# Gated cross-attention block with shared and top-4 routed expert feed-forward

A Trainium2 kernel in raw Bass, and a series of changes to it. Each change is traced through the code, then its result is given.

`gated_block` runs gated cross-attention over 16 batches of 128 tokens and keeps the residual rows in `y_all` and the normalised rows in `yn_dram`. `experts` then works through six chunks of a shared expert, four before and two after the routed experts. The DVE ranks the top-4 choices, the Pool queue scatters rows into `xs_dram` by expert, and the PE, ACT and DVE process 79 tiles of 128 rows with double-buffered tiles. Weights are split by the Pool engine (the first chunk's upper part by ACT) into an upper and a lower part in two halves of `w_split`, and their products use three terms. All engines are ordered by hand-counted semaphores such as `w_lo_done`, `tile_done`, `d_done`, `acc_done` and `added`.

## The inputs

The reference program's inputs, by name, type and shape:

~~~text
x: float32 [16, 128, 512]
ctx_2048: float32 [16, 128, 512]
g_xattn: float32 [1]
g_ffn: float32 [1]
L0_ffn_w_router: float32 [512, 16]
L0_ffn_w_gate: float32 [16, 512, 256]
L0_ffn_w_up: float32 [16, 512, 256]
L0_ffn_w_down: float32 [16, 256, 512]
L0_ffn_w_sh_gate: float32 [512, 1408]
L0_ffn_w_sh_up: float32 [512, 1408]
L0_ffn_w_sh_down: float32 [1408, 512]
L0_ffn_w_sh_expert_gate: float32 [512, 1]
~~~

## The kernel

This version passes the check below. Parts that the changes do not touch are left out, as marked.

~~~python
from contextlib import ExitStack
import concourse.bass as bass
from concourse import mybir
F32 = mybir.dt.float32
F32R = mybir.dt.float32r
U32 = mybir.dt.uint32
I32 = mybir.dt.int32
ALU = mybir.AluOpType
ACT = mybir.ActivationFunctionType
AX_X = mybir.AxisListType.X
P = 128
class Group:
    def __init__(self, q, r):
        self.q, self.r, self.g = q, r, 4 * r + q
    def known(self):
        return isinstance(self.r, int)
    def at_least(self, n):
        return not self.known() or self.g >= n
    def before(self, n):
        return not self.known() or self.g < n
class Chunk:
    BEFORE_EXPERTS = 4
    def __init__(self, n, ex):
# ... lines 24 to 28 left out
        self.at = 0 if n == 0 else (n - 1) * ex.FE + ex.HALF
    def unit(self, t):
        return 4 * self.n + t
    def tile(self, t, f):
        return t if self.tiles == 1 else 2 * self.unit(t) - 4 + f
    def slot(self, t, f):
        return t % 2 if self.tiles == 1 else f
    def last_tile(self):
        return self.tile(self.ex.NT - 1, self.tiles - 1)
    def piece(self, tile, i):
        at = i * self.ex.PIECE
        return tile[:, at:at + (self.ex.KC * self.width if i < 2 else self.tiles * self.ex.D)]
class Experts:
    TERMS = ((0, 0), (1, 0), (0, 1))
    PIECE = 1024
# ... lines 44 to 57 left out
    def half(self, j, a):
        at = (2 * j + a) * 3 * self.PIECE
        return self.w_split[:, at:at + 3 * self.PIECE]
    def load_chunk(self, eng, c, landed):
        cols = slice(c.at, c.at + c.width)
        for i in range(2):
            eng.dma_start(c.piece(self.w_raw, i).rearrange("p (k f) -> p k f", k=self.KC),
                          self.ws[i][:, cols].rearrange("(k p) f -> p k f", p=P)).then_inc(landed, 16)
        eng.dma_start(c.piece(self.w_raw, 2).rearrange("p (k d) -> p k d", d=self.D),
                      self.ws[2][cols, :].rearrange("(k p) d -> p k d", p=P)).then_inc(landed, 16)
# ... lines 68 to 85 left out
def gated_block(nc, x, ctx_in, g_xattn, g_ffn, w_router, w_gate, w_up, w_down, ws_gate, ws_up, ws_down, w_eg, out):
    B, TOK, D = x.shape
    NE, _, FE = w_gate.shape
    FS = ws_gate.shape[1]
    HEADS = 8
    HD = TOK // HEADS
    HG = 4
    GR = HG * HD
    NG = B * HEADS // HG
    KC = D // P
    SCALE = float(HD) ** -0.5
    EPS = 1e-5
    PAD = 96
    TOP = 4
    NCOL = NE + 1
    assert TOK == P and D == 512 and KC == 4 and HG * 32 == P and NG == 32 and FE == 256 and TOP == KC
    with ExitStack() as whole:
        def sem(name):
            return whole.enter_context(nc.semaphore(name))
        def held(stack, name, shape, dt=F32):
            return stack.enter_context(nc.sbuf_tensor(name, shape, dt))
# ... lines 107 to 117 left out
        score_ps = whole.enter_context(nc.psum_tensor("score_ps", [P, 2, 2, D], F32))
# ... lines 119 to 121 left out
        ps = lambda name, shape, dt=F32: attn.enter_context(nc.psum_tensor(name, shape, dt))
# ... lines 123 to 161 left out
        halves = {n: nc.dram_tensor(f"{n}_dram", (B, HEADS, HD, D), F32, kind="Internal").ap()
                  for n in ("q_hi", "q_lo", "k_hi", "k_lo")}
        yn_dram = nc.dram_tensor("yn_dram", (B, TOK, D), F32, kind="Internal").ap()
# ... lines 165 to 190 left out
        def batch_back(s):
            return 2 * s.r - 1 if s.q == 0 else 2 * s.r
        def batch_late(s):
            return 2 * s.r - 1 if s.q == 1 else 2 * s.r
        def has_back(s):
            return s.q % 2 == 0 and s.at_least(2)
        def has_late(s):
            return s.q % 2 == 1 and s.at_least(3)
        def prepared(s):
            return s.q % 2 == 0 and s.before(NG - 4)
# ... lines 201 to 208 left out
        def fix_rows(eng, stack, i):
            if stack is q_stack:
                eng.memset(stack[i][0:PAD, :, :].bitcast(F32), 0.0).then_inc(fixed_rows[i], 1)
            else:
                eng.memset(stack[i][0:PAD + 2, :, :].bitcast(F32), -1.0).then_inc(fixed_rows[i], 1)
        block = attn.enter_context(nc.Block())
        @block.sync
        def _(sp):
            def load_rows(b, j, waits):
                if waits:
                    sp.wait_ge(xn_done, b - 1)
                    sp.wait_ge(k_lo_done, b - 1)
                sp.dma_start(x_in[j], x[b]).then_inc(x_loaded[j], 16)
                sp.dma_start(k_in[j], ctx_in[b]).then_inc(k_loaded[j], 16)
# ... lines 223 to 228 left out
            def load_values(j, b, half):
                sp.dma_start(v_rows[j][:, :], ctx_in[b][half * GR:(half + 1) * GR, :]).then_inc(v_loaded[j], 16)
# ... lines 231 to 236 left out
            def half_of_pair(i):
                return i // 2
            def store_max_rows(i, g):
                sp.wait_ge(mhi_done, g + 1)
                sp.dma_start(q_stack[i][PAD:PAD + 1, :, :].bitcast(F32), max_hi[:, :].bitcast(F32)).then_inc(max_rows[i], 16)
                sp.wait_ge(mlo_done, g + 1)
                sp.dma_start(q_stack[i][PAD + 1:PAD + 2, :, :].bitcast(F32), max_lo[:, :].bitcast(F32)).then_inc(max_rows[i], 16)
# ... lines 244 to 255 left out
            def keep_y(b, j):
                sp.wait_ge(yn_done, b + 1)
                sp.dma_start(y_all[:, bass.ds(b * D, D)], x_res[j][:, :]).then_inc(y_kept[j], 16)
                sp.dma_start(yn_dram[b], yn[:, :]).then_inc(yn_stored, 16)
            def slot(s):
# ... lines 261 to 287 left out
        def _(pool):
            def lower_keys(b, j):
                pool.wait_ge(k_hi_done, b + 1)
                pool.tensor_tensor(k_lo[j], in_chunks(k_in[j]), k_hi[j].bitcast(F32), ALU.subtract).then_inc(k_lo_done, 1)
            def deviation(b, j):
                pool.wait_ge(ve_done, b + 1)
                pool.tensor_tensor(rstd[j][:, :], var_eps[j][:, :], expo[:, :], ALU.pow).then_inc(rstd_done, 1)
            def prepare(b, j, n):
# ... lines 296 to 301 left out
                pool.tensor_scalar(flat(xn[j]), x_in[j], mean_var[j][:, 0:1], rstd[j][:, 0:1],
                                   ALU.subtract, ALU.mult).then_inc(xn_done, 1)
                lower_queries(b, j)
            def lower_queries(b, j):
                pool.wait_ge(q_hi_done, b + 1)
                pool.tensor_tensor(q_lo[j], xn[j][:, :, :], q_hi[j].bitcast(F32), ALU.subtract).then_inc(q_lo_done, 1)
# ... lines 308 to 326 left out
            def reciprocal_deviation(b):
                pool.wait_ge(ve2_done, b + 1)
                pool.tensor_tensor(rstd2[:, :], var_eps2[:, :], expo[:, :], ALU.pow).then_inc(rstd2_done, 1)
            def split_yn(b):
                at = bass.ds(b * TOK, TOK)
                pool.wait_ge(ynhi_done, b + 1)
                pool.tensor_tensor(yn_t[:, 1, :, at], yn32[:, :, :], yn_t[:, 0, :, at].bitcast(F32),
                                   ALU.subtract).then_inc(ynlo_done, 1)
# ... lines 335 to 341 left out
            for i in range(3):
                pool.wait_ge(ex.w_hi_done, i + 1)
                pool.tensor_tensor(first_chunk.piece(ex.half(0, 1), i), first_chunk.piece(w_raw, i),
                                   first_chunk.piece(ex.half(0, 0), i).bitcast(F32), ALU.subtract).then_inc(ex.w_lo_done, 1)
            reciprocal_deviation(B - 1)
            split_yn(B - 1)
# ... lines 348 to 394 left out
            def upper_weights(i):
                act.activation(first_chunk.piece(ex.half(0, 0), i), first_chunk.piece(w_raw, i),
                               ACT.Copy).then_inc(ex.w_hi_done, 1)
# ... lines 398 to 404 left out
        def _(dve):
            def statistics(j, n):
                dve.wait_ge(x_loaded[j], 16 * n + 16)
                dve.bn_stats(bn[:, j, :], x_in[j]).then_inc(bn_done, 1)
            def first_variance(b, j):
                dve.bn_aggr(mean_var[j][:, :], bn[:, j, :]).then_inc(mv_done, 1)
                dve.wait_ge(mv_done, b + 1)
                dve.tensor_scalar(var_eps[j][:, :], mean_var[j][:, 1:2], EPS, None, ALU.add).then_inc(ve_done, 1)
            fix_rows(dve, q_stack, 1)
            for j in range(2):
# ... lines 415 to 418 left out
                dve.tensor_scalar(flat(xn[j]), x_in[j], mean_var[j][:, 0:1], rstd[j][:, 0:1],
                                  ALU.subtract, ALU.mult).then_inc(xn_done, 1)
                dve.wait_ge(q_hi_done, j + 1)
                dve.tensor_tensor(q_lo[j], xn[j][:, :, :], q_hi[j].bitcast(F32), ALU.subtract).then_inc(q_lo_done, 1)
# ... lines 423 to 426 left out
            dve.wait_ge(s_tanh, 1)
            def unit(q, g, u):
                n = 8 * g + u
                dve.wait_ge(sa_done, n + 1)
                if u == 0 and not (isinstance(g, int) and g < 2):
                    dve.wait_ge(vm_done, g - 1)
                dve.tensor_reduce(maxima[q % 2][:, 2 * u:2 * u + 2], sa_ps[:, u % 2, :, :], AX_X, ALU.max).then_inc(max_done, 1)
# ... lines 434 to 445 left out
            def normalise(q, g, b):
# ... lines 447 to 453 left out
                dve.tensor_tensor(dst, view[:, :, :, 0:HD], recip[:, :, :, :].to_broadcast([P, KC, HG, HD]),
                                  ALU.mult).then_inc(norm_done, 1)
            def residual(b, j, n):
                dve.wait_ge(back_done, b + 1)
                dve.wait_ge(res_loaded[j], 16 * n + 16)
                dve.scalar_tensor_tensor(out=x_res[j][:, :], in0=m_ps[:, :], scalar=tanh_g[:, 0:1], in1=x_res[j][:, :],
                                         op0=ALU.mult, op1=ALU.add).then_inc(y_done, 1)
                dve.wait_ge(y_done, b + 1)
                dve.bn_stats(bn2[:, :], x_res[j][:, :]).then_inc(bn2_done, 1)
            def variance(b):
                dve.bn_aggr(mean_var2[:, :], bn2[:, :]).then_inc(mv2_done, 1)
                dve.wait_ge(mv2_done, b + 1)
                dve.tensor_scalar(var_eps2[:, :], mean_var2[:, 1:2], EPS, None, ALU.add).then_inc(ve2_done, 1)
            def normed(b, j):
                dve.wait_ge(rstd2_done, b + 1)
# ... lines 469 to 471 left out
                dve.tensor_scalar(yn[:, :], x_res[j][:, :], mean_var2[:, 0:1], rstd2[:, 0:1],
                                  ALU.subtract, ALU.mult).then_inc(yn_done, 1)
            def upper_half(b):
                dve.wait_ge(yn32_done, b + 1)
                dve.tensor_scalar(yn_t[:, 0, :, bass.ds(b * TOK, TOK)], yn32[:, :, :], 1.0, None, ALU.mult).then_inc(ynhi_done, 1)
            def batch_of_previous(s):
                return 2 * s.r + (s.q + 1) // 2 - 1
# ... lines 479 to 530 left out
        def _(pe):
# ... lines 532 to 583 left out
            ORDER = (("TSTSTSTSV", "TSTSOTSTSV", "TSTSMTSTSV", "TSTSBTSTSV"),
# ... lines 585 to 636 left out
            by_values(3, NG - 1, KC - 1)
            pe.wait_ge(ex.w_lo_done, 1)
            pe.wait_ge(ynlo_done, 8)
            pe.wait_ge(max_done, 8 * NG)
            ex.first_products(pe, first_chunk, 0, 0, 0)
            pe.wait_ge(yn32_done, B - 1)
            outputs_t(NG - 1)
            pe.wait_ge(ex.w_lo_done, 2)
            ex.first_products(pe, first_chunk, 0, 0, 1)
            pe.wait_ge(norm_done, NG)
# ... lines 647 to 653 left out
def experts(nc, whole, sem, ex, y_all, yn_dram, ident, w_r, tanh_g, out):
    B, TOK, D = out.shape
    NE, FE, KC, SPAN, NT, HALF = ex.NE, ex.FE, ex.KC, ex.SPAN, ex.NT, ex.HALF
    TT = SPAN // TOK
    TOP = 4
    NCOL = NE + 1
    NSH = ex.FS // FE
    NTILE = B * TOP + NE - 1
    ROWS = NTILE * P
    FIRST = Chunk.BEFORE_EXPERTS
    BUFFER = 6 * ex.PIECE
    assert HALF == P and NSH == 5 and FE == 2 * P and NT == 4 and TT == 4 and TOK == P and B == NE
    stack = whole.enter_context(ExitStack())
    def held(at, name, shape, dt=F32):
        return at.enter_context(nc.sbuf_tensor(name, shape, dt))
    sb = lambda name, shape, dt=F32: held(stack, name, shape, dt)
    ps = lambda name, shape, dt=F32: stack.enter_context(nc.psum_tensor(name, shape, dt))
    w_raw, w_split, g_ps, u_ps = ex.w_raw, ex.w_split, ex.g_ps, ex.u_ps
    RING = 10
    with ExitStack() as place:
        hit = held(place, "hit", [P, TOP, NE * B])
        part = held(place, "part", [P, TOP, NE * B])
        logits_t = held(place, "logits_t", [P, SPAN])
        logits = held(place, "logits", [P, B, NCOL])
        ids = held(place, "ids", [P, NE, B])
        bound = held(place, "bound", [P, NE, 16])
        restart = held(place, "restart", [P, NE * B])
        before = held(place, "before", [P, P])
        ones = held(place, "ones", [P, P])
# ... lines 683 to 709 left out
    number = sb("number", [P, 1])
    row2 = sb("row2", [P, 2])
    zero = sb("zero", [P, D])
    d_ps = [ps(f"d_ps{i}", [P, D]) for i in range(4)]
    xs_dram = nc.dram_tensor("xs_dram", (ROWS, D), F32, kind="Internal").ap()
    res_dram = nc.dram_tensor("res_dram", (ROWS, D), F32, kind="Internal").ap()
    w_loaded, w_fetched, w_hi_done, w_lo_done, g_done, u_done = ex.w_loaded, ex.w_fetched, ex.w_hi_done, ex.w_lo_done, ex.g_done, ex.u_done
    s_const, s_route, s_routed, s_etop, s_thg = (sem(n) for n in ("s_fconst", "s_route", "s_routed", "s_etop", "s_thg"))
    th_done, gated_done, hid_done, h_hi_done, h_lo_done = (sem(n) for n in ("th_done", "gated_done", "hid_done", "h_hi_done", "h_lo_done"))
    d_done, acc_done = sem("d_done"), sem("acc_done")
    router_done, logits_t_done, turned, logits_done = sem("router_done"), sem("logits_t_done"), sem("turned"), sem("logits_done")
    mask_done, ranked, rank_kept, pos_done = sem("mask_done"), sem("ranked"), sem("rank_kept"), sem("pos_done")
    row2_done, row2_turned, tables_done = sem("row2_done"), sem("row2_turned"), sem("tables_done")
    s_zero, cleared = sem("s_zero"), sem("cleared")
    staged = [sem(f"staged{i}") for i in range(4)]
    scattered = [sem(f"scattered{i}") for i in range(4)]
    x_loaded = [sem(f"xs_loaded{i}") for i in range(2)]
    res_stored = [sem(f"res_stored{i}") for i in range(2)]
    xt_done, xhi_done, xlo_done = sem("xt_done"), sem("xhi_done"), sem("xlo_done")
    gu_done, eth_done, egated_done, ehid_done = sem("gu_done"), sem("eth_done"), sem("egated_done"), sem("ehid_done")
    ht_done, hthi_done, htlo_done = sem("ht_done"), sem("hthi_done"), sem("htlo_done")
    tile_done, res_done, w_free = sem("tile_done"), sem("res_done"), sem("w_free")
    gathered = [sem(f"gathered{i}") for i in range(RING)]
    added = sem("added")
    out_stored = sem("out_stored")
    shared = [Chunk(n, ex) for n in range(1 + NSH)]
    early, late = shared[:FIRST], shared[FIRST:]
    ADDED = (1, 2, 2, 2, 2, 2, 2, 3)
    TILES_A = early[-1].last_tile() + 1
    UNITS_A = NT * FIRST
# ... lines 740 to 742 left out
    def tiles_in_turn(eng, one):
        for i in range(2):
            one(i, i)
        with eng.Fori(1, (NTILE - 3) // 2) as r:
            for j in range(2):
                one(2 * r + j, j)
        for i in range(NTILE - 3, NTILE):
            one(i, i % 2)
    def first_two(i):
        return isinstance(i, int) and i < 2
    def ahead(i):
        return not isinstance(i, int) or i + 2 < NTILE
    block = whole.enter_context(nc.Block())
    @block.sync
    def _(sp):
        sp.wait_ge(w_lo_done, 3 * early[1].order)
        ex.load_chunk(sp, early[1], w_loaded)
        sp.wait_ge(s_zero, 1)
        sp.dma_start(xs_dram.rearrange("(p r) d -> p r d", p=P),
                     zero[:, :].rearrange("p (o d) -> p o d", o=1).to_broadcast([P, NTILE, D])).then_inc(cleared, 16)
        sp.wait_ge(w_lo_done, 3 * early[2].order)
        ex.load_chunk(sp, early[2], w_loaded)
        sp.wait_ge(w_lo_done, 3 * early[3].order)
        ex.load_chunk(sp, early[3], w_loaded)
        sp.wait_ge(pos_done, 1)
        for b in range(B):
            if b >= 4:
                sp.wait_ge(scattered[b % 4], 64 * (b // 4))
            sp.dma_start(stage[b % 4][:, :], yn_dram[b]).then_inc(staged[b % 4], 16)
        for j in range(4):
            sp.wait_ge(scattered[j], 64 * (B // 4))
        def load_rows(i, j):
            sp.dma_start(x_rows[j][:, :], xs_dram[bass.ds(i * P, P), :]).then_inc(x_loaded[j], 16)
        def store_rows(i, j):
            sp.wait_ge(res_done, i + 1)
            sp.dma_start(res_dram[bass.ds(i * P, P), :], res[j][:, :]).then_inc(res_stored[j], 16)
        def tile(i, j):
            if ahead(i):
                sp.wait_ge(xt_done, i + 1)
                load_rows(i + 2, j)
            if not (isinstance(i, int) and i == 0):
                store_rows(i - 1, 1 - j)
        for i in range(2):
            load_rows(i, i)
        tiles_in_turn(sp, tile)
        store_rows(NTILE - 1, (NTILE - 1) % 2)
        rows = out.rearrange("b p d -> p b d")
        for t in range(NT - 1):
            sp.wait_ge(acc_done, 4 * (NT * NSH + t) + 4)
            sp.dma_start(rows[:, t * TT:(t + 1) * TT, :],
                         y_all[:, t * TT * D:(t + 1) * TT * D].rearrange("p (b d) -> p b d", b=TT)).then_inc(out_stored, 16)
        for b in range(B - TT, B):
            sp.wait_ge(acc_done, NT * NT * NSH + b + 1)
            sp.dma_start(out[b], y_all[:, b * D:(b + 1) * D]).then_inc(out_stored, 16)
        sp.wait_ge(out_stored, 16 * (NT - 1 + TT))
    @block.gpsimd
    def _(pool):
        def split(order):
            if order < FIRST:
                pool.wait_ge(w_loaded, 48 * order + 48)
            else:
                pool.wait_ge(w_fetched, 48 * (order - FIRST) + 48)
            for i in range(3):
                raw = w_raw[:, i * ex.PIECE:(i + 1) * ex.PIECE]
                hi, lo = (ex.half(order % 2, a)[:, i * ex.PIECE:(i + 1) * ex.PIECE] for a in range(2))
                pool.tensor_copy(hi, raw).then_inc(w_hi_done, 1)
                pool.wait_ge(w_hi_done, 3 * order + i + 1)
                pool.tensor_tensor(lo, raw, hi.bitcast(F32), ALU.subtract).then_inc(w_lo_done, 1)
        def load(order):
            pool.wait_ge(w_lo_done, 3 * order)
            if order < FIRST + NE:
                ex.load_expert(pool, order - FIRST, w_fetched)
            else:
                ex.load_chunk(pool, late[order - FIRST - NE], w_fetched)
        def scatter(b):
            pool.wait_ge(staged[b % 4], 16 * (b // 4) + 16)
            for k in range(TOP):
                n = k * B + b
                pool.indirect_dma_start(out=xs_dram[:, :], out_offset=bass.IndirectOffsetOnAxis(ap=pos[:, n:n + 1], axis=0),
                                        in_=stage[b % 4][:, :], in_offset=None,
                                        bounds_check=ROWS - 1).then_inc(scattered[b % 4], 16)
        def gather(b):
            for k in range(TOP):
                n, i = k * B + b, (4 * b + k) % RING
                if 4 * b + k >= RING:
                    pool.wait_ge(added, 4 * b + k - RING + 1)
                pool.indirect_dma_start(out=ring[i][:, :], out_offset=None, in_=res_dram[:, :],
                                        in_offset=bass.IndirectOffsetOnAxis(ap=pos[:, n:n + 1], axis=0),
                                        bounds_check=ROWS - 1).then_inc(gathered[i], 16)
        pool.memset(zero[:, :], 0.0).then_inc(s_zero, 1)
        pool.iota(ids[:, :, :], pattern=[[1, NE], [0, B]], base=0, channel_multiplier=0,
# ... lines 834 to 838 left out
        pool.memset(ones[:, :], 1.0).then_inc(s_const, 1)
        pool.memset(restart[:, :], 1.0).then_inc(s_const, 1)
        pool.memset(sign[:, :], 1.0).then_inc(s_const, 1)
        pool.wait_ge(s_const, 6)
        pool.memset(restart[:, :].rearrange("p (e b) -> p e b", b=B)[:, :, 0:1], 0.0).then_inc(s_const, 1)
        pool.memset(sign[:, :].rearrange("p (e o) -> p e o", o=2)[:, :, 1:2], -1.0).then_inc(s_const, 1)
        pool.memset(bound[:, :, 0:1], -1.0).then_inc(s_const, 1)
        pool.affine_select(out=before[:, :], in_=ones[:, :], compare_op=ALU.is_gt, fill=0.0,
                           base=0, pattern=[[1, P]], channel_multiplier=-1).then_inc(s_const, 1)
        def scatter_beside(n, units):
            for x in units:
                pool.wait_ge(g_done, 2 * x - 3)
                for b in range(n, n + 2):
                    scatter(b)
                n += 2
        split(1)
        pool.wait_ge(d_done, 16)
        split(2)
        pool.wait_ge(pos_done, 1)
        pool.wait_ge(cleared, 16)
        scatter_beside(0, (6, 7))
        pool.wait_ge(d_done, 16 * 2)
        split(3)
        load(4)
        scatter_beside(4, (8, 9, 10, 11))
        pool.wait_ge(d_done, 16 * 3)
        split(4)
        load(5)
        scatter_beside(12, (12, 13))
        pool.wait_ge(d_done, 16 * 4)
        split(5)
        pool.wait_ge(tables_done, 1)
        for e in range(2, NE + 1):
            load(FIRST + e)
            past = pool.value_load(ends[0:1, e - 2:e - 1], min_val=1, max_val=NTILE + 1)
            pool.wait_ge(tile_done, past)
            pool.sem_inc(w_free, 1)
            pool.wait_ge(w_free, e - 1)
            split(FIRST + e)
        load(FIRST + NE + 1)
        for j in range(2):
            pool.wait_ge(res_stored[j], 16 * ((NTILE + 1 - j) // 2))
        for b in range(4):
            gather(b)
# ... lines 883 to 886 left out
    def _(act):
        def hidden(c):
            for t in range(NT):
                for f in range(c.tiles):
                    y, i, x = c.tile(t, f), c.slot(t, f), c.unit(t)
                    act.wait_ge(g_done, y + 1)
                    if y >= 2:
                        act.wait_ge(hid_done, y - 1)
# ... lines 895 to 908 left out
        def upper_rows(i, j):
            act.wait_ge(xt_done, i + 1)
            if not first_two(i):
                act.wait_ge(gu_done, i - 1)
            act.activation(x_split[j][:, 0, :, :].rearrange("p k t -> p (k t)"), xt_ps[j], ACT.Copy).then_inc(xhi_done, 1)
        def result(i, j):
            act.wait_ge(tile_done, i + 2)
            if not first_two(i):
                act.wait_ge(res_stored[j], 16 * ((i - j) // 2) if isinstance(i, int) else 16 * half_of(i, j))
            act.activation(res[j][:, :], o_ps[j][:, :], ACT.Copy).then_inc(res_done, 1)
        def half_of(i, j):
            return pair[0] - (1 if j == 1 else 0)
        def tile(i, j):
            act.wait_ge(gu_done, i + 1)
            if not first_two(i):
                act.wait_ge(ehid_done, i - 1)
            act.activation(e_th[j], gu_ps[j][:, 0:FE], ACT.Tanh, scale=0.5).then_inc(eth_done, 1)
            if not (isinstance(i, int) and i == 0):
                result(i - 1, 1 - j)
            if ahead(i):
                upper_rows(i + 2, j)
            act.wait_ge(ht_done, i + 1)
            if not first_two(i):
                act.wait_ge(tile_done, i)
            act.activation(h_rows[j][:, 0, :, :].rearrange("p f t -> p (f t)"), ht_ps[j], ACT.Copy).then_inc(hthi_done, 1)
# ... lines 934 to 946 left out
        result(NTILE - 1, (NTILE - 1) % 2)
        act.wait_ge(ehid_done, NTILE)
        for c in late:
            hidden(c)
    @block.vector
    def _(dve):
        n_steps = [0]
        def step(ins):
            ins.then_inc(s_routed, 1)
            n_steps[0] += 1
            dve.wait_ge(s_routed, n_steps[0])
        def keep_logits():
            dve.wait_ge(turned, 1)
            dve.tensor_copy(logits[:, :, :].rearrange("p (t i) e -> p i t e", t=NT),
                            g_ps[0].rearrange("p (i t e) -> p i t e", i=TT, t=NT)[:, :, :, 0:NCOL]).then_inc(logits_done, 1)
        def gate():
            dve.wait_ge(s_thg, 1)
            step(dve.tensor_scalar(th_gate[:, :], th_gate[:, :], 0.5, 0.5, ALU.mult, ALU.add))
            step(dve.tensor_scalar(col[:, :], th_gate[:, :], tanh_g[:, 1:2], None, ALU.mult))
# ... lines 966 to 973 left out
        def places():
# ... lines 975 to 978 left out
            step(dve.tensor_copy(top_f[:, :, :], top_i[:, :, 0:TOP]))
        def weights():
            dve.wait_ge(s_etop, 1)
            step(dve.tensor_reduce(e_sum[:, :, :].rearrange("p b o -> p (b o)"), e_top[:, :, :], AX_X, ALU.add))
# ... lines 983 to 985 left out
        def chosen():
# ... lines 987 to 993 left out
            for k in range(2):
                dve.tensor_tensor(part[:, k, :], hit[:, 2 * k, :], hit[:, 2 * k + 1, :], ALU.add).then_inc(s_routed, 1)
            n_steps[0] += 2
            dve.wait_ge(s_routed, n_steps[0])
            dve.tensor_tensor(part[:, 2, :], part[:, 0, :], part[:, 1, :], ALU.add).then_inc(mask_done, 1)
        def ranks():
            dve.wait_ge(ranked, 1)
            total, within = d_ps[3][:, 0:NE * B], d_ps[3][:, NE * B:2 * NE * B]
            step(dve.tensor_tensor_scan(upto[:, :], restart[:, :], total, 0.0, ALU.mult, ALU.add))
            step(dve.tensor_tensor(part[:, 0, :], upto[:, :], total, ALU.subtract))
            dve.tensor_tensor(part[:, 1, :], part[:, 0, :], within, ALU.add).then_inc(rank_kept, 1)
        def positions():
            dve.wait_ge(rank_kept, 1)
# ... lines 1007 to 1013 left out
            step(dve.scalar_tensor_tensor(out=part[:, 2, :].rearrange("p (e b) -> p e b", b=B),
                                          in0=start[:, :].rearrange("p (e o) -> p e o", o=1).to_broadcast([P, NE, B]),
                                          scalar=float(P), in1=part[:, 1, :].rearrange("p (e b) -> p e b", b=B),
                                          op0=ALU.mult, op1=ALU.add))
            for k in range(TOP):
                dve.tensor_tensor(hit[:, k, :], hit[:, k, :], part[:, 2, :], ALU.mult).then_inc(s_routed, 1)
            n_steps[0] += TOP
            dve.wait_ge(s_routed, n_steps[0])
            step(dve.tensor_reduce(upto[:, 0:TOP * B].rearrange("p (k b) -> p k b", b=B),
                                   hit[:, :, :].rearrange("p k (e b) -> p k b e", b=B), AX_X, ALU.add))
            dve.tensor_copy(pos[:, :], upto[:, 0:TOP * B]).then_inc(pos_done, 1)
        def tile_tables():
            tiles, end, past, odd = few
            step(dve.tensor_scalar(past[:, :], end[:, :], number[:, 0:1], None, ALU.is_le))
            step(dve.tensor_tensor(odd[:, :], past[:, :], sign[:, :], ALU.mult))
            step(dve.tensor_reduce(row2[:, 0:1], past[:, 0:NE - 1], AX_X, ALU.add))
            step(dve.tensor_reduce(row2[:, 1:2], odd[:, 0:NE - 1], AX_X, ALU.add))
            step(dve.tensor_scalar(row2[:, 0:1], row2[:, 0:1], 3.0, float(3 * FIRST + 2), ALU.mult, ALU.add))
            step(dve.tensor_scalar(row2[:, 1:2], row2[:, 1:2], float(BUFFER if FIRST % 2 == 0 else -BUFFER),
                                   float(0 if FIRST % 2 == 0 else BUFFER), ALU.mult, ALU.add))
            dve.tensor_scalar(ends[:, :], end[:, :], 1.0, None, ALU.add).then_inc(row2_done, 1)
        def keep_tables():
            dve.wait_ge(row2_turned, 1)
            dve.tensor_copy(tables[0:1, :], d_ps[3][0:1, 0:2 * P]).then_inc(tables_done, 1)
        def accumulate(c, t):
            x = c.unit(t)
            for i in range(TT):
                dve.wait_ge(d_done, 4 * x + i + 1)
                if x >= 4:
                    dve.wait_ge(acc_done, 4 * x + i - 15)
                b, since = t * TT + i, x - UNITS_A
                if 0 <= since and b < sum(ADDED[:since + 1]):
                    dve.wait_ge(added, 4 * b + 4)
                y_b = y_all[:, b * D:(b + 1) * D]
                dve.scalar_tensor_tensor(out=y_b, in0=d_ps[i][:, :], scalar=col[:, b:b + 1],
                                         in1=y_b, op0=ALU.mult, op1=ALU.add).then_inc(acc_done, 1)
        def add_rows(b, x):
            dve.wait_ge(acc_done, 4 * x)
            y_b = y_all[:, b * D:(b + 1) * D]
            for k in range(TOP):
                i = (4 * b + k) % RING
                dve.wait_ge(gathered[i], 16 * ((4 * b + k) // RING) + 16)
                if k:
                    dve.wait_ge(added, 4 * b + k)
                dve.scalar_tensor_tensor(out=y_b, in0=ring[i][:, :], scalar=w_top[:, b, k:k + 1], in1=y_b,
                                         op0=ALU.mult, op1=ALU.add).then_inc(added, 1)
        def hidden(c, t):
            for f in range(c.tiles):
                y, i = c.tile(t, f), c.slot(t, f)
                dve.wait_ge(th_done, y + 1)
                dve.scalar_tensor_tensor(out=th[i][:, :], in0=th[i][:, :], scalar=1.0, in1=g_ps[i],
                                         op0=ALU.add, op1=ALU.mult).then_inc(gated_done, 1)
                dve.wait_ge(gated_done, y + 1)
                dve.wait_ge(u_done, y + 1)
                if y >= 2:
                    dve.wait_ge(h_hi_done, y - 1)
                dve.scalar_tensor_tensor(out=hid[i][:, :], in0=th[i][:, :], scalar=0.5, in1=u_ps[i],
                                         op0=ALU.mult, op1=ALU.mult).then_inc(hid_done, 1)
        def lower_hidden(c, t):
            for f in range(c.tiles):
                y, i = c.tile(t, f), c.slot(t, f)
# ... lines 1075 to 1077 left out
        def routing(n, t):
            if (n, t) == (0, 1):
                largest()
            elif (n, t) == (0, 2):
                places()
            elif (n, t) == (0, 3):
                weights()
                chosen()
            elif (n, t) == (1, 1):
                positions()
                tile_tables()
        def chunk(c, before):
            for t in range(NT):
                hidden(c, t)
                if c.n == 0 and t == 1:
                    keep_logits()
                    gate()
                if c.n == 1 and t == 1:
                    ranks()
                if c.n == 2 and t == 0:
                    keep_tables()
                lower_hidden(c, t)
                if t:
                    accumulate(c, t - 1)
                elif before:
                    accumulate(before, NT - 1)
                routing(c.n, t)
                u = NT * (c.n - FIRST) + t
                if u >= 0:
                    for b in range(sum(ADDED[:u]), sum(ADDED[:u + 1])):
                        add_rows(b, c.unit(t))
        def lower_rows(i, j):
            dve.wait_ge(xhi_done, i + 1)
            dve.tensor_tensor(x_split[j][:, 1, :, :].rearrange("p k t -> p (k t)"), xt_ps[j],
                              x_split[j][:, 0, :, :].rearrange("p k t -> p (k t)").bitcast(F32), ALU.subtract).then_inc(xlo_done, 1)
        def tile(i, j):
            dve.wait_ge(eth_done, i + 1)
            dve.scalar_tensor_tensor(out=e_th[j], in0=e_th[j], scalar=1.0, in1=gu_ps[j][:, 0:FE],
                                     op0=ALU.add, op1=ALU.mult).then_inc(egated_done, 1)
            dve.wait_ge(egated_done, i + 1)
            if not first_two(i):
                dve.wait_ge(ht_done, i - 1)
            dve.scalar_tensor_tensor(out=e_hid[j], in0=e_th[j], scalar=0.5, in1=gu_ps[j][:, FE:2 * FE],
                                     op0=ALU.mult, op1=ALU.mult).then_inc(ehid_done, 1)
            if ahead(i):
                lower_rows(i + 2, j)
            dve.wait_ge(hthi_done, i + 1)
            dve.tensor_tensor(h_rows[j][:, 1, :, :].rearrange("p f t -> p (f t)"), ht_ps[j],
                              h_rows[j][:, 0, :, :].rearrange("p f t -> p (f t)").bitcast(F32), ALU.subtract).then_inc(htlo_done, 1)
# ... lines 1127 to 1136 left out
    def _(pe):
        def first_products(c, t, f):
            y = c.tile(t, f)
            if t == 0 and f == 0:
                pe.wait_ge(w_lo_done, 3 * c.order + 2)
            if y >= 2:
                pe.wait_ge(hid_done, y - 1)
# ... lines 1144 to 1147 left out
        def router():
            for n, (a, k) in enumerate((a, k) for a in range(2) for k in range(KC)):
                for t in range(NT):
                    mm = pe.matmul(d_ps[3][32 * t:32 * t + 32, :], w_r[:, k, :],
                                   ex.yn_t[:, a, k, t * SPAN:(t + 1) * SPAN].bitcast(F32), start=(n == 0), stop=(n == 2 * KC - 1))
            mm.then_inc(router_done, 1)
# ... lines 1154 to 1158 left out
                mm = pe.transpose(g_ps[0][:, i * P:(i + 1) * P], logits_t[:, i * P:(i + 1) * P], ident[:, :])
            mm.then_inc(turned, 1)
        def rank():
            pe.wait_ge(mask_done, 1)
            pe.wait_ge(acc_done, 4 * shared[1].unit(0))
            pe.matmul(d_ps[3][:, 0:NE * B], ones[:, :], part[:, 2, :], start=True, stop=True)
            pe.matmul(d_ps[3][:, NE * B:2 * NE * B], before[:, :], part[:, 2, :], start=True, stop=True).then_inc(ranked, 1)
        def turn_row2():
            pe.wait_ge(row2_done, 1)
            pe.wait_ge(acc_done, 4 * shared[1].unit(3))
            for i in range(2):
                mm = pe.matmul(d_ps[3][0:1, i * P:(i + 1) * P], row2[:, i:i + 1], ident[:, :], start=True, stop=True)
            mm.then_inc(row2_turned, 1)
        def down(c, t):
            x = c.unit(t)
            if t == 0:
                pe.wait_ge(w_lo_done, 3 * c.order + 3)
            pe.wait_ge(h_lo_done, c.tile(t, c.tiles - 1) + 1)
            for i in range(TT):
                if x == 0 and i == 2:
                    turn_logits()
                if x == shared[1].unit(0) and i == 3:
                    pe.wait_ge(rank_kept, 1)
                if x == shared[1].unit(3) and i == 3:
                    pe.wait_ge(tables_done, 1)
                if x >= 1:
                    pe.wait_ge(acc_done, 4 * x + i - 3)
                if c is late[0] and t == 0:
                    pe.wait_ge(res_done, NTILE)
                    pe.wait_ge(htlo_done, NTILE)
                n = 0
                for f in range(c.tiles):
                    for a, b in ex.TERMS:
                        w = c.piece(ex.half(c.j, b), 2).rearrange("p (k d) -> p k d", d=D)
                        mm = pe.matmul(d_ps[i][:, :], h_split[t % 2][:, a, f, i * P:(i + 1) * P], w[:, f, :],
                                       start=(n == 0), stop=(n == 3 * c.tiles - 1))
                        n += 1
                mm.then_inc(d_done, 1)
        def chunk(c, before):
            for t in range(NT):
                for f in range(c.tiles):
                    if not (c.n == 0 and t < 2) and not (c is late[0] and t == 0 and f == 0):
                        first_products(c, t, f)
                    if c.n == 1 and t == 1 and f == 0:
                        rank()
                    if c.n == 2 and t == 0 and f == 0:
                        turn_row2()
                if t:
                    down(c, t - 1)
                elif before:
                    down(before, NT - 1)
        def turn_rows(i, j):
            pe.wait_ge(x_loaded[j], 16 * (i // 2) + 16 if isinstance(i, int) else 16 * pair[0] + 32)
            if first_two(i):
                pe.wait_ge(hid_done, TILES_A)
            else:
                pe.wait_ge(xlo_done, i - 1)
            for k in range(KC):
                mm = pe.transpose(xt_ps[j][:, k * P:(k + 1) * P], x_rows[j][:, k * P:(k + 1) * P], ident[:, :])
            mm.then_inc(xt_done, 1)
        def up(i, j):
            need = pe.value_load(tables[0:1, bass.ds(i, 1)], min_val=3 * FIRST + 2, max_val=3 * (FIRST + NE))
            at = pe.value_load(tables[0:1, bass.ds(i + P, 1)], min_val=0, max_val=BUFFER)
            pe.wait_ge(w_lo_done, need)
            pe.wait_ge(xlo_done, i + 1)
            if not first_two(i):
                pe.wait_ge(ehid_done, i - 1)
            n = 0
            for k in range(KC):
                for a, b in ex.TERMS:
                    mm = pe.matmul(gu_ps[j], x_split[j][:, b, k, :], w_split[:, bass.ds(at + (a * 3 * ex.PIECE + k * 2 * FE), 2 * FE)],
                                   start=(n == 0), stop=(n == 3 * KC - 1))
                    n += 1
            mm.then_inc(gu_done, 1)
        def turn_hidden(i, j):
            pe.wait_ge(ehid_done, i + 1)
            if first_two(i):
                pe.wait_ge(acc_done, 4 * UNITS_A)
            else:
                pe.wait_ge(htlo_done, i - 1)
            for f in range(2):
                mm = pe.transpose(ht_ps[j][:, f * P:(f + 1) * P], e_hid[j][:, f * P:(f + 1) * P], ident[:, :])
            mm.then_inc(ht_done, 1)
        def down_rows(i, j):
            need = pe.value_load(tables[0:1, bass.ds(i, 1)], min_val=3 * FIRST + 2, max_val=3 * (FIRST + NE))
            at = pe.value_load(tables[0:1, bass.ds(i + P, 1)], min_val=0, max_val=BUFFER)
            pe.wait_ge(w_lo_done, need + 1)
            pe.wait_ge(htlo_done, i + 1)
            if not first_two(i):
                pe.wait_ge(res_done, i - 1)
            n = 0
            for f in range(2):
                for a, b in ex.TERMS:
                    mm = pe.matmul(o_ps[j][:, :], h_rows[j][:, a, f, :], w_split[:, bass.ds(at + (b * 3 * ex.PIECE + 2 * ex.PIECE + f * D), D)],
                                   start=(n == 0), stop=(n == 5))
                    n += 1
            mm.then_inc(tile_done, 1)
        pair = [None]
        def tile(i, j):
            up(i, j)
            if not (isinstance(i, int) and i == 0):
                down_rows(i - 1, 1 - j)
            if ahead(i):
                turn_rows(i + 2, j)
            turn_hidden(i, j)
        router()
        for n, c in enumerate(early):
            chunk(c, early[n - 1] if n else None)
        for i in range(2):
            turn_rows(i, i)
        down(early[-1], NT - 1)
        pe.wait_ge(tables_done, 1)
        pe.sem_inc(tile_done, 1)
        for i in range(2):
            tile(i, i)
        with pe.Fori(1, (NTILE - 3) // 2) as r:
            for j in range(2):
                pair[0] = r
                tile(2 * r + j, j)
        for i in range(NTILE - 3, NTILE):
            tile(i, i % 2)
        pe.wait_ge(ehid_done, NTILE)
        pe.wait_ge(xlo_done, NTILE)
        first_products(late[0], 0, 0)
        down_rows(NTILE - 1, (NTILE - 1) % 2)
        for n, c in enumerate(late):
            chunk(c, late[n - 1] if n else None)
        down(late[-1], NT - 1)
_INS = ['x', 'ctx_2048', 'g_xattn', 'g_ffn', 'L0_ffn_w_router', 'L0_ffn_w_gate', 'L0_ffn_w_up', 'L0_ffn_w_down',
        'L0_ffn_w_sh_gate', 'L0_ffn_w_sh_up', 'L0_ffn_w_sh_down', 'L0_ffn_w_sh_expert_gate']
def kernel(**inputs):
# ... lines 1290 to 1295 left out
    for name in _INS:
        a = _np.ascontiguousarray(inputs[name])
        arrays[f"in_{name}_dram"] = a
        args.append(nc.dram_tensor(f"in_{name}_dram", a.shape, _mybir.dt.from_np(a.dtype), kind="ExternalInput").ap())
    shape = tuple(inputs['x'].shape)
    args.append(nc.dram_tensor("out_0_dram", shape, _mybir.dt.float32, kind="ExternalOutput").ap())
# ... lines 1302 to 1305 left out
~~~

## The check

Each version is built for the chip and then run in the instruction-level simulator with its race detector on. The run must end, and the outputs must be finite and agree with the reference within bounds. A version can fail by a data race (a PSUM bank conflict among them), a semaphore race, a deadlock, NaN or inf, wrong values, a read of memory that it has not written, or a refusal by the build. The simulator fills memory that was never written with NaN and refuses most reads of bytes that still belong to an earlier tile.

## Change 1, to the kernel above

~~~diff
--- before.py
+++ after.py
@@ -670,6 +670,7 @@
     ps = lambda name, shape, dt=F32: stack.enter_context(nc.psum_tensor(name, shape, dt))
     w_raw, w_split, g_ps, u_ps = ex.w_raw, ex.w_split, ex.g_ps, ex.u_ps
     RING = 10
+    UNDER_WAY = 3
     with ExitStack() as place:
         hit = held(place, "hit", [P, TOP, NE * B])
         part = held(place, "part", [P, TOP, NE * B])
@@ -722,7 +723,7 @@
     row2_done, row2_turned, tables_done = sem("row2_done"), sem("row2_turned"), sem("tables_done")
     s_zero, cleared = sem("s_zero"), sem("cleared")
     staged = [sem(f"staged{i}") for i in range(4)]
-    scattered = [sem(f"scattered{i}") for i in range(4)]
+    scattered = [sem(f"scattered{i}") for i in range(UNDER_WAY)]
     x_loaded = [sem(f"xs_loaded{i}") for i in range(2)]
     res_stored = [sem(f"res_stored{i}") for i in range(2)]
     xt_done, xhi_done, xlo_done = sem("xt_done"), sem("xhi_done"), sem("xlo_done")
@@ -765,12 +766,14 @@
         sp.wait_ge(w_lo_done, 3 * early[3].order)
         ex.load_chunk(sp, early[3], w_loaded)
         sp.wait_ge(pos_done, 1)
+        def all_landed(b):
+            for m in range(TOP * b + TOP - UNDER_WAY, TOP * b + TOP):
+                sp.wait_ge(scattered[m % UNDER_WAY], 16 * (m // UNDER_WAY) + 16)
         for b in range(B):
             if b >= 4:
-                sp.wait_ge(scattered[b % 4], 64 * (b // 4))
+                all_landed(b - 4)
             sp.dma_start(stage[b % 4][:, :], yn_dram[b]).then_inc(staged[b % 4], 16)
-        for j in range(4):
-            sp.wait_ge(scattered[j], 64 * (B // 4))
+        all_landed(B - 1)
         def load_rows(i, j):
             sp.dma_start(x_rows[j][:, :], xs_dram[bass.ds(i * P, P), :]).then_inc(x_loaded[j], 16)
         def store_rows(i, j):
@@ -817,10 +820,12 @@
         def scatter(b):
             pool.wait_ge(staged[b % 4], 16 * (b // 4) + 16)
             for k in range(TOP):
-                n = k * B + b
+                n, m = k * B + b, TOP * b + k - UNDER_WAY
+                if m >= 0:
+                    pool.wait_ge(scattered[m % UNDER_WAY], 16 * (m // UNDER_WAY) + 16)
                 pool.indirect_dma_start(out=xs_dram[:, :], out_offset=bass.IndirectOffsetOnAxis(ap=pos[:, n:n + 1], axis=0),
                                         in_=stage[b % 4][:, :], in_offset=None,
-                                        bounds_check=ROWS - 1).then_inc(scattered[b % 4], 16)
+                                        bounds_check=ROWS - 1).then_inc(scattered[m % UNDER_WAY], 16)
         def gather(b):
             for k in range(TOP):
                 n, i = k * B + b, (4 * b + k) % RING
@@ -845,26 +850,23 @@
         pool.memset(bound[:, :, 0:1], -1.0).then_inc(s_const, 1)
         pool.affine_select(out=before[:, :], in_=ones[:, :], compare_op=ALU.is_gt, fill=0.0,
                            base=0, pattern=[[1, P]], channel_multiplier=-1).then_inc(s_const, 1)
-        def scatter_beside(n, units):
-            for x in units:
-                pool.wait_ge(g_done, 2 * x - 3)
-                for b in range(n, n + 2):
-                    scatter(b)
-                n += 2
         split(1)
         pool.wait_ge(d_done, 16)
         split(2)
         pool.wait_ge(pos_done, 1)
         pool.wait_ge(cleared, 16)
-        scatter_beside(0, (6, 7))
+        for b in range(0, 6):
+            scatter(b)
         pool.wait_ge(d_done, 16 * 2)
         split(3)
         load(4)
-        scatter_beside(4, (8, 9, 10, 11))
+        for b in range(6, 12):
+            scatter(b)
         pool.wait_ge(d_done, 16 * 3)
         split(4)
         load(5)
-        scatter_beside(12, (12, 13))
+        for b in range(12, 16):
+            scatter(b)
         pool.wait_ge(d_done, 16 * 4)
         split(5)
         pool.wait_ge(tables_done, 1)
@@ -1028,7 +1030,7 @@
             step(dve.tensor_tensor(odd[:, :], past[:, :], sign[:, :], ALU.mult))
             step(dve.tensor_reduce(row2[:, 0:1], past[:, 0:NE - 1], AX_X, ALU.add))
             step(dve.tensor_reduce(row2[:, 1:2], odd[:, 0:NE - 1], AX_X, ALU.add))
-            step(dve.tensor_scalar(row2[:, 0:1], row2[:, 0:1], 3.0, float(3 * FIRST + 2), ALU.mult, ALU.add))
+            step(dve.tensor_scalar(row2[:, 0:1], row2[:, 0:1], 3.0, float(3 * FIRST + 3), ALU.mult, ALU.add))
             step(dve.tensor_scalar(row2[:, 1:2], row2[:, 1:2], float(BUFFER if FIRST % 2 == 0 else -BUFFER),
                                    float(0 if FIRST % 2 == 0 else BUFFER), ALU.mult, ALU.add))
             dve.tensor_scalar(ends[:, :], end[:, :], 1.0, None, ALU.add).then_inc(row2_done, 1)
@@ -1216,9 +1218,12 @@
             for k in range(KC):
                 mm = pe.transpose(xt_ps[j][:, k * P:(k + 1) * P], x_rows[j][:, k * P:(k + 1) * P], ident[:, :])
             mm.then_inc(xt_done, 1)
-        def up(i, j):
-            need = pe.value_load(tables[0:1, bass.ds(i, 1)], min_val=3 * FIRST + 2, max_val=3 * (FIRST + NE))
+        def weights_of(i):
+            need = pe.value_load(tables[0:1, bass.ds(i, 1)], min_val=3 * FIRST + 3, max_val=3 * (FIRST + NE))
             at = pe.value_load(tables[0:1, bass.ds(i + P, 1)], min_val=0, max_val=BUFFER)
+            return need, at
+        def up(i, j, weights):
+            need, at = weights
             pe.wait_ge(w_lo_done, need)
             pe.wait_ge(xlo_done, i + 1)
             if not first_two(i):
@@ -1240,9 +1245,7 @@
                 mm = pe.transpose(ht_ps[j][:, f * P:(f + 1) * P], e_hid[j][:, f * P:(f + 1) * P], ident[:, :])
             mm.then_inc(ht_done, 1)
         def down_rows(i, j):
-            need = pe.value_load(tables[0:1, bass.ds(i, 1)], min_val=3 * FIRST + 2, max_val=3 * (FIRST + NE))
             at = pe.value_load(tables[0:1, bass.ds(i + P, 1)], min_val=0, max_val=BUFFER)
-            pe.wait_ge(w_lo_done, need + 1)
             pe.wait_ge(htlo_done, i + 1)
             if not first_two(i):
                 pe.wait_ge(res_done, i - 1)
@@ -1255,12 +1258,14 @@
             mm.then_inc(tile_done, 1)
         pair = [None]
         def tile(i, j):
-            up(i, j)
-            if not (isinstance(i, int) and i == 0):
-                down_rows(i - 1, 1 - j)
+            last = isinstance(i, int) and i == NTILE - 1
+            following = None if last else weights_of(i + 1)
             if ahead(i):
                 turn_rows(i + 2, j)
             turn_hidden(i, j)
+            if not last:
+                up(i + 1, 1 - j, following)
+                down_rows(i, j)
         router()
         for n, c in enumerate(early):
             chunk(c, early[n - 1] if n else None)
@@ -1269,6 +1274,7 @@
         down(early[-1], NT - 1)
         pe.wait_ge(tables_done, 1)
         pe.sem_inc(tile_done, 1)
+        up(0, 0, weights_of(0))
         for i in range(2):
             tile(i, i)
         with pe.Fori(1, (NTILE - 3) // 2) as r:
~~~

The change rotates scatters over three `scattered` semaphores with at most three under way, removes their `g_done` pacing, and runs `up(i + 1)` before `down_rows(i)` with a whole-expert weight count. Two things are to be checked: whether the `w_lo_done` count that `up(i + 1)` awaits is reachable without tile i's `tile_done`, and whether every wait in `all_landed` and `scatter` covers the scatters it stands for.

On the PE queue `tile(i)` now issues `turn_rows(i + 2)`, `turn_hidden(i)`, `up(i + 1)` and `down_rows(i)`, with `up(0)` in front. Written out over the 79 tiles, this is the matmul order of the kernel above, where `up(i + 1)` opened the next trip ahead of `down_rows(i)`. The gate `pool.wait_ge(tile_done, past)` is untouched. The awaited count rises from the second to the third `w_lo_done` of one `split`, and between those two the pool waits only for its own `w_hi_done`. So no further `tile_done` is needed, and `down_rows(i)` is covered by the count that `up(i)` awaited.

Scatter s = 4b + k increments `scattered[s % 3]`, since `m` is s - 3, and is issued only after scatter s - 3 brought that semaphore to `16 * (m // UNDER_WAY) + 16`. Each semaphore has one scatter in flight, so a count names one scatter. `all_landed(b)` awaits 4b + 1 to 4b + 3, and 4b + 3 was itself issued behind the wait for 4b. The operands of a scatter stay guarded by `staged`, `pos_done` and `cleared`, and `split(3)` to `split(5)` still await `d_done`.

Verdict: it passes the check.

Result: the version passed the check.

## Change 2, on top of change 1

~~~diff
--- before.py
+++ after.py
@@ -723,7 +723,7 @@
     row2_done, row2_turned, tables_done = sem("row2_done"), sem("row2_turned"), sem("tables_done")
     s_zero, cleared = sem("s_zero"), sem("cleared")
     staged = [sem(f"staged{i}") for i in range(4)]
-    scattered = [sem(f"scattered{i}") for i in range(UNDER_WAY)]
+    scattered = [sem(f"scattered{i}") for i in range(4)]
     x_loaded = [sem(f"xs_loaded{i}") for i in range(2)]
     res_stored = [sem(f"res_stored{i}") for i in range(2)]
     xt_done, xhi_done, xlo_done = sem("xt_done"), sem("xhi_done"), sem("xlo_done")
@@ -766,27 +766,27 @@
         sp.wait_ge(w_lo_done, 3 * early[3].order)
         ex.load_chunk(sp, early[3], w_loaded)
         sp.wait_ge(pos_done, 1)
-        def all_landed(b):
-            for m in range(TOP * b + TOP - UNDER_WAY, TOP * b + TOP):
-                sp.wait_ge(scattered[m % UNDER_WAY], 16 * (m // UNDER_WAY) + 16)
         for b in range(B):
             if b >= 4:
-                all_landed(b - 4)
+                sp.wait_ge(scattered[b % 4], 64 * (b // 4))
             sp.dma_start(stage[b % 4][:, :], yn_dram[b]).then_inc(staged[b % 4], 16)
-        all_landed(B - 1)
+        for j in range(4):
+            sp.wait_ge(scattered[j], 64 * (B // 4))
         def load_rows(i, j):
             sp.dma_start(x_rows[j][:, :], xs_dram[bass.ds(i * P, P), :]).then_inc(x_loaded[j], 16)
         def store_rows(i, j):
             sp.wait_ge(res_done, i + 1)
             sp.dma_start(res_dram[bass.ds(i * P, P), :], res[j][:, :]).then_inc(res_stored[j], 16)
         def tile(i, j):
-            if ahead(i):
-                sp.wait_ge(xt_done, i + 1)
-                load_rows(i + 2, j)
+            if not isinstance(i, int) or i + 3 < NTILE:
+                sp.wait_ge(xt_done, i + 2)
+                load_rows(i + 3, 1 - j)
             if not (isinstance(i, int) and i == 0):
                 store_rows(i - 1, 1 - j)
         for i in range(2):
             load_rows(i, i)
+        sp.wait_ge(xt_done, 1)
+        load_rows(2, 0)
         tiles_in_turn(sp, tile)
         store_rows(NTILE - 1, (NTILE - 1) % 2)
         rows = out.rearrange("b p d -> p b d")
@@ -822,10 +822,10 @@
             for k in range(TOP):
                 n, m = k * B + b, TOP * b + k - UNDER_WAY
                 if m >= 0:
-                    pool.wait_ge(scattered[m % UNDER_WAY], 16 * (m // UNDER_WAY) + 16)
+                    pool.wait_ge(scattered[m // TOP % 4], 64 * (m // (4 * TOP)) + 16 * (m % TOP) + 16)
                 pool.indirect_dma_start(out=xs_dram[:, :], out_offset=bass.IndirectOffsetOnAxis(ap=pos[:, n:n + 1], axis=0),
                                         in_=stage[b % 4][:, :], in_offset=None,
-                                        bounds_check=ROWS - 1).then_inc(scattered[m % UNDER_WAY], 16)
+                                        bounds_check=ROWS - 1).then_inc(scattered[b % 4], 16)
         def gather(b):
             for k in range(TOP):
                 n, i = k * B + b, (4 * b + k) % RING
~~~

The change counts scatters on four per-batch `scattered` semaphores, with waits inside a batch's count, and loads `x_rows` three tiles ahead. Two things are to be checked: whether each partial count awaited in `scatter` can be reached only by the scatters it stands for, and whether `load_rows(i + 3, 1 - j)` writes `x_rows` only after `turn_rows(i + 1)` has read it.

All four scatters of batch 0 carry `.then_inc(scattered[b % 4], 16)` and add to `scattered[0]`. For k = 0, 1 and 2 `m` is negative, so they are issued with no wait between them. For k = 3 `m` is 0, and the pool waits for `scattered[0]` at 64 * 0 + 16 * 0 + 16 = 16.

That 16 stands for k = 0, but three DMAs in flight feed the same semaphore. The Trainium skill's page "DMA: Bandwidth & Descriptors" says that the engines finish independently and that DMAs sharing a semaphore fill each other's count. The increments of k = 1 or k = 2 can meet the wait with k = 0 still under way, which is a semaphore race. Reuse of `stage` awaits full multiples of 64, so on a chip only the bound of three under way would be lost, not data.

The loads hold: `turn_rows(i + 1)` reads `x_rows[1 - j]` and raises `xt_done` to i + 2, the count awaited before `load_rows(i + 3, 1 - j)`. The version fails at the wait in `scatter`.

Verdict: it fails with a semaphore race.

Result: the version failed with a semaphore race.

~~~text
SemaphoreRace: Pool (I-4598) waits for semaphore $198 scattered0 >= 16, which can be met by Pool (I-4589) (incremented it to 16) and also by Pool (I-4595) (incremented it to 48): on hardware the wait may pass after either.
~~~

## Change 3, on top of change 1

~~~diff
--- before.py
+++ after.py
@@ -723,7 +723,7 @@
     row2_done, row2_turned, tables_done = sem("row2_done"), sem("row2_turned"), sem("tables_done")
     s_zero, cleared = sem("s_zero"), sem("cleared")
     staged = [sem(f"staged{i}") for i in range(4)]
-    scattered = [sem(f"scattered{i}") for i in range(UNDER_WAY)]
+    scattered = [sem(f"scattered{i}") for i in range(4)]
     x_loaded = [sem(f"xs_loaded{i}") for i in range(2)]
     res_stored = [sem(f"res_stored{i}") for i in range(2)]
     xt_done, xhi_done, xlo_done = sem("xt_done"), sem("xhi_done"), sem("xlo_done")
@@ -780,13 +780,15 @@
             sp.wait_ge(res_done, i + 1)
             sp.dma_start(res_dram[bass.ds(i * P, P), :], res[j][:, :]).then_inc(res_stored[j], 16)
         def tile(i, j):
-            if ahead(i):
-                sp.wait_ge(xt_done, i + 1)
-                load_rows(i + 2, j)
+            if not isinstance(i, int) or i + 3 < NTILE:
+                sp.wait_ge(xt_done, i + 2)
+                load_rows(i + 3, 1 - j)
             if not (isinstance(i, int) and i == 0):
                 store_rows(i - 1, 1 - j)
         for i in range(2):
             load_rows(i, i)
+        sp.wait_ge(xt_done, 1)
+        load_rows(2, 0)
         tiles_in_turn(sp, tile)
         store_rows(NTILE - 1, (NTILE - 1) % 2)
         rows = out.rearrange("b p d -> p b d")
~~~

The change allocates four `scattered` semaphores while the indexing stays modulo `UNDER_WAY`, and makes the sync queue load `x_rows` three tiles ahead. Two things are to be checked: whether the waits in `all_landed` and `scatter` name the same semaphores and counts as the increments, and whether `load_rows(i + 3, 1 - j)` starts only after `turn_rows(i + 1)` has read that buffer.

In `scatter`, s = 4b + k gives `m` = s - 3, so the increment on `scattered[m % UNDER_WAY]` goes to index s % 3. The wait on the line above it uses the same index and the count `16 * (m // UNDER_WAY) + 16`, which is scatter s - 3's own. `all_landed` uses the same two expressions for 4b + 1 to 4b + 3. Every index is 0, 1 or 2 on both sides, so the fourth semaphore is never named and no count moves.

`turn_rows(i + 1)` reads `x_rows[1 - j]`, and its last transpose raises `xt_done` to i + 2. The sync queue waits for that count before `load_rows(i + 3, 1 - j)`, and for `xt_done` at 1 before tile 2 goes into buffer 0. Trips 0 to 75 load tiles 3 to 78, each once.

The wait also stands in front of `store_rows(i - 1, 1 - j)`. Ahead of `turn_rows(i + 1)` the PE has `down_rows(i - 2)`, whose `htlo_done` follows ACT's `result(i - 3)`. Of the stores, that awaits the one of tile i - 5, issued four trips of `tile` earlier, and the rows of tile i + 1 were loaded in trip i - 2. No circle forms.

Verdict: it passes the check.

Result: the version passed the check.
